# A change to a kernel

A Trainium2 kernel in Tile for eight cores. Each change is traced through the code before it is run; then its result is given, and at the end why.

## The inputs

From the reference program:

~~~python
kernel_name = 'mk_adaln_d1_jaxref_r8_2bd802'
~~~

The reference program's inputs, by name, type and shape, before any split over the cores:

~~~text
L0_attn_x: bfloat16 [8, 512, 128]
L0_attn_Wqkv: bfloat16 [384, 128]
L0_attn_bqkv: bfloat16 [384]
L0_attn_Wout: bfloat16 [128, 128]
L0_attn_bout: bfloat16 [128]
L0_attn_gamma: bfloat16 [128]
L0_attn_beta: bfloat16 [128]
L0_ffn_ln1_w: bfloat16 [128]
L0_ffn_ln1_b: bfloat16 [128]
L0_ffn_w_qkv: bfloat16 [128, 384]
L0_ffn_w_proj: bfloat16 [128, 128]
L0_ffn_ln2_w: bfloat16 [128]
L0_ffn_ln2_b: bfloat16 [128]
L0_ffn_gate_w: bfloat16 [128, 8]
L0_ffn_gate_b: bfloat16 [8]
L0_ffn_w1: bfloat16 [8, 128, 512]
L0_ffn_w2: bfloat16 [8, 512, 128]
L0_c: bfloat16 [8, 128]
L0_wmod: bfloat16 [128, 768]
~~~

## The kernel

This version passes the check below. Parts that the changes do not touch are left out, as marked.

~~~python
# ... lines 1 to 3 stand in the diff
from concourse import mybir
F32 = mybir.dt.float32
BF = mybir.dt.bfloat16
FH = mybir.dt.float16
U32 = mybir.dt.uint32
A = mybir.AluOpType
AF = mybir.ActivationFunctionType
PSUM = bass.MemoryType.PSUM
P = 128
NT = 4
# ... lines 14 to 25 stand in the diff
    def __getitem__(self, k):
        return self.t[k]
class Sched:
    JOINT = ("exp", "tanh")
    OUT = {"pe": 0.2, "act": 0.19, "dve": 0.14, "pool": 0.09}
    def __init__(self, pools):
# ... lines 32 to 43 stand in the diff
                pred.update(lastw.get(k, ()))
                readers.setdefault(k, []).append(o["i"])
            for k in o["w"]:
                if k in self.JOINT:
                    lastw.setdefault(k, []).append(o["i"])
                else:
                    pred.update(lastw.get(k, ()))
                    pred.update(readers.get(k, ()))
# ... lines 52 to 135 stand in the diff
def _consts():
    ident = np.eye(P, dtype=np.float32)
    causal = np.triu(np.ones((64, 64), np.float32))
    causal = np.concatenate([causal, causal], axis=0)
    m16 = (np.arange(P)[:, None] // HE == np.arange(H)[None, :]).astype(np.float32)
    hm = np.repeat(m16.reshape(P, 4, 4).sum(1), P, axis=1)
    bd = np.repeat(m16, HE + 1, axis=1)
    code = np.concatenate([ident * (e + 1) - 1 for e in range(NE)], axis=1)
    iota8 = np.tile(np.arange(NE, dtype=np.float32), (P, 1))
# ... lines 145 to 150 stand in the diff
    e2[0, :, HE] = hi
    e2[1, :, HE] = eps - np.float32(hi)
# ... lines 153 to 159 stand in the diff
    I = {k[3:]: v for k, v in ins.items()}
    x, c = I["attn_x"], I["c"]
    tabs = [nc.inline_tensor(t, name=n) for t, n in zip(_consts(), ("t_id", "t_sel", "t_mask", "t_code"))]
    from contextlib import ExitStack
    with ExitStack() as st:
        cp = st.enter_context(tc.tile_pool(name="cp", bufs=1))
        wk = st.enter_context(tc.tile_pool(name="wk", bufs=NT))
        sp = st.enter_context(tc.tile_pool(name="sp", bufs=1, space=PSUM))
        mp = st.enter_context(tc.tile_pool(name="mp", bufs=1, space=PSUM))
        sch = Sched({"m": (mp, 4), "s": (sp, 2)})
        op, ptile = sch.op, sch.ptile
        def load(shape, dt, name, src, eng=nc.sync):
            t = cp.tile(shape, dt, name=name)
            eng.dma_start(out=t[:], in_=src)
            return t
        def row(v, r=1):
            return v[:].rearrange("(r d) -> r d", r=r)
# ... lines 177 to 182 stand in the diff
        ccol = load([P, 1], BF, "ccol", col(c[0]), nc.scalar)
        wmod = load([P, 6 * P], BF, "wmod", I["wmod"][:], nc.scalar)
# ... lines 185 to 194 stand in the diff
        nc.sync.dma_start(out=lncol[:, 0:1], in_=col(I["ffn_ln1_w"]))
        nc.sync.dma_start(out=lncol[:, 1:2], in_=col(I["ffn_ln1_b"]))
        w2qkv = load([P, 3 * P], BF, "w2qkv", I["ffn_w_qkv"][:])
        wproj = load([P, P], BF, "wproj", I["ffn_w_proj"][:])
        nc.sync.dma_start(out=vecb[0:1, :], in_=row(I["ffn_ln2_w"]))
        nc.sync.dma_start(out=vecb[1:2, :], in_=row(I["ffn_ln2_b"]))
        nc.sync.dma_start(out=vecb[2:3, 0:NE], in_=row(I["ffn_gate_b"]))
        gw = load([P, NE], BF, "gw", I["ffn_gate_w"][:])
        codes = load([P, NE + NE * P], FH, "codes", tabs[3][:])
        w1 = load([P, NE, 512], BF, "w1", I["ffn_w1"].rearrange("e d h -> d e h"))
# ... lines 205 to 218 stand in the diff
        bd = masks[:, 576:576 + 144]
        iota8 = codes[:, 0:NE]
        code = codes[:, NE:NE + NE * P]
        nhalf = cp.tile([P, 4], F32, name="nhalf")
        nc.gpsimd.memset(nhalf[:], -0.5)
        V, G, S, T = nc.vector, nc.gpsimd, nc.scalar, nc.tensor
        th = cp.tile([P, 1], F32, name="th")
        sc = cp.tile([P, 1], FH, name="sc")
        wT = cp.tile([P, 3, P], BF, name="wT")
        mods = cp.tile([P, 2], F32, name="mods")
        scb = cp.tile([P, P], FH, name="scb")
        lncf = cp.tile([P, 2], F32, name="lncf")
        mb = cp.tile([P, 4, P], F32, name="mb")
        gg = cp.tile([P, 2, P], F32, name="gg")
# ... lines 233 to 236 left out
        xb = cp.tile([P, NT, P], F32, name="xb")
# ... lines 238 to 240 left out
        wo2 = cp.tile([P, 2, P], FH, name="wo2")
# ... lines 242 to 244 left out
        bo2 = cp.tile([1, 2, P], FH, name="bo2")
        def setup():
            op("act", 0.1, lambda: S.activation(th[:], ccol[:], AF.Tanh, scale=0.5), ["ccol"], ["th"])
            op("dve", 0.07, lambda: V.scalar_tensor_tensor(out=sc[:], in0=th[:], scalar=1.0, in1=ccol[:], op0=A.add, op1=A.mult), ["th", "ccol"], ["sc"])
            wp = ptile("m", [P, 3, P])
            def f():
                for j in range(3):
                    T.matmul(wp[:, j, :], wq_n[:, j, :], ident, start=(j == 0), stop=(j == 2))
            op("pe", 0.6, f, ["wq_n", "ident"], [wp])
            op("act", 0.37, lambda: S.copy(wT[:], wp[:]), [wp], ["wT"])
            mo_ = ptile("m", [P, 2])
            def f():
                for j in range(2):
                    T.matmul(mo_[:, j:j + 1], wmod[:, j * P:(j + 1) * P], sc[:], start=(j == 0), stop=(j == 1))
            op("pe", 0.2, f, ["wmod", "sc"], [mo_])
            def f():
                V.tensor_scalar(out=mods[:, 0:1], in0=mo_[:, 0:1], scalar1=0.5, scalar2=None, op0=A.mult)
                V.tensor_scalar(out=mods[:, 1:2], in0=mo_[:, 1:2], scalar1=0.5, scalar2=1.0, op0=A.mult, op1=A.add)
            op("dve", 0.13, f, [mo_], ["mods"])
            op("pool", 0.23, lambda: G.tensor_copy(out=scb[:], in_=sc[:, 0:1].to_broadcast([P, P])), ["sc"], ["scb"])
            mbp = ptile("m", [P, 4, P])
            op("pe", 0.53, lambda: T.matmul(mbp[:], scb[:], wmod[:, 2 * P:6 * P], start=True, stop=True), ["scb", "wmod"], [mbp])
            op("act", 0.48, lambda: S.activation(mb[:], mbp[:], AF.Copy, scale=0.5), [mbp], ["mb"])
            def clamp(k, src):
                nm = f"g{k}"
                op("pool", 0.3, lambda: G.tensor_scalar(out=sg[:, k, :], in0=src, scalar1=0.0, scalar2=2.0, op0=A.is_ge, op1=A.mult), ["mb"], ["s" + nm])
                op("pool", 0.26, lambda: G.tensor_scalar(out=sg[:, k, :], in0=sg[:, k, :], scalar1=-1.0, scalar2=1.0, op0=A.add, op1=A.mult), ["s" + nm], ["s" + nm])
                op("pool", 0.4, lambda: G.tensor_tensor(out=gg[:, k, :], in0=sg[:, k, :], in1=src, op=A.mult), ["s" + nm, "mb"], [nm])
                op("pool", 0.26, lambda: G.tensor_scalar(out=gg[:, k, :], in0=gg[:, k, :], scalar1=0.25, scalar2=None, op0=A.max), [nm], [nm])
                op("pool", 0.4, lambda: G.tensor_tensor(out=gg[:, k, :], in0=sg[:, k, :], in1=gg[:, k, :], op=A.mult), ["s" + nm, nm], [nm])
            clamp(0, mb[:, 0, :])
# ... lines 276 to 283 stand in the diff
            op("pe", 0.22, lambda: T.matmul(wop[:], wo_n[:], ident, start=True, stop=True), ["wo_n", "ident"], [wop])
            def f():
                V.tensor_reduce(out=wsum[:, 0:1], in_=wop[:], axis=mybir.AxisListType.X, op=A.add)
                V.tensor_reduce(out=bsum[:, 0:1], in_=va[0:1, 2, :], axis=mybir.AxisListType.X, op=A.add)
                V.tensor_scalar(out=wsum[:, 1:2], in0=wsum[:, 0:1], scalar1=1.0 / P, scalar2=None, op0=A.mult)
                V.tensor_scalar(out=bsum[:, 1:2], in0=bsum[:, 0:1], scalar1=1.0 / P, scalar2=None, op0=A.mult)
                V.tensor_scalar(out=wof[:], in0=wop[:], scalar1=wsum[:, 1:2], scalar2=None, op0=A.subtract)
                V.tensor_scalar(out=bof[:], in0=va[0:1, 2, :], scalar1=bsum[:, 1:2], scalar2=None, op0=A.subtract)
            op("dve", 1.05, f, [wop, "va"], ["wof"])
            op("pool", 0.23, lambda: G.tensor_copy(out=wo2[:, 0, :], in_=wof[:]), ["wof"], ["wo2"])
            op("pool", 0.41, lambda: G.tensor_tensor(out=wo2[:, 1, :], in0=wof[:], in1=gam[:], op=A.mult), ["wof", "gam"], ["wo2"])
            op("pool", 0.23, lambda: G.tensor_copy(out=bo2[:, 0, :], in_=bof[:]), ["wof"], ["wo2"])
            op("pool", 0.41, lambda: G.tensor_tensor(out=bo2[:, 1, :], in0=bof[:], in1=gam[0:1, :], op=A.mult), ["wof", "gam"], ["wo2"])
            op("pool", 0.41, lambda: G.tensor_tensor(out=gbe[:], in0=gg[:, 0, :], in1=va[:, 1, :], op=A.mult), ["g0", "va"], ["gbe"])
            for i in range(NT):
                op("pool", 0.38, lambda i=i: G.tensor_tensor(out=xb[:, i, :], in0=xt[:, i, :], in1=gbe[:], op=A.add), ["xt", "gbe"], [f"xb{i}"])
                if i == 0:
                    op("pool", 0.26, lambda: G.tensor_scalar(out=cb1[:], in0=mb[:, 2, :], scalar1=1.0, scalar2=1.0, op0=A.add, op1=A.mult), ["mb"], ["cb1"])
                    op("pool", 0.13, lambda: G.tensor_copy(out=lncf[:], in_=lncol[:]), ["lncol"], ["lncf"])
            vbp = ptile("m", [P, 2, P])
            def f():
                for k, r in enumerate(("ln2w", "ln2b")):
                    T.matmul(vbp[:, k, :], sel(r), vecb[:], start=(k == 0), stop=(k == 1))
            op("pe", 0.4, f, ["vecb", "sel"], [vbp])
            op("act", 0.27, lambda: S.copy(vb[:], vbp[:]), [vbp], ["vb"])
            clamp(1, mb[:, 3, :])
        def rstd(tag, src_keys, stat, scale=None, eps=1e-5):
            ve = wk.tile([P, 1], F32, name="ve" + tag)
            rs = wk.tile([P, 1], F32, name="rs" + tag)
            if scale is None:
                op("pool", 0.175, lambda: G.tensor_scalar(out=ve[:], in0=stat, scalar1=eps, scalar2=None, op0=A.add), src_keys, [ve.name])
            else:
                op("pool", 0.175, lambda: G.tensor_scalar(out=ve[:], in0=stat, scalar1=scale, scalar2=eps, op0=A.mult, op1=A.add), src_keys, [ve.name])
            op("pool", 0.505, lambda: G.tensor_tensor(out=rs[:], in0=ve[:], in1=nhalf[:, 0:1], op=A.pow), [ve.name], [rs.name])
            return rs[:], rs.name
        def ln_stats(tag, keys, src):
            s6 = wk.tile([P, 6], F32, name="s6" + tag)
            mv = wk.tile([P, 2], F32, name="mv" + tag)
            op("dve", 0.2, lambda: V.bn_stats(out=s6[:], in_=src()), keys, [s6.name])
            op("dve", 0.075, lambda: V.bn_aggr(out=mv[:], in_=s6[:]), [s6.name], [mv.name])
            rs, rk = rstd(tag, [mv.name], mv[:, 1:2])
            return mv[:, 0:1], mv.name, rs, rk
        hT = cp.tile([P, NT, P], FH, name="hT")
        qk = cp.tile([P, NT, 2, P], FH, name="qk")
        vones = cp.tile([P, NT, H, 9], FH, name="vones")
        nc.gpsimd.memset(vones[:, :, :, 8:9], 1.0)
        v2 = cp.tile([P, NT, H, 9], FH, name="v2")
        nc.gpsimd.memset(v2[:, :, :, 8:9], 1.0)
        ktok = cp.tile([P, NT, P], FH, name="ktok")
        x1 = cp.tile([P, NT, P], F32, name="x1")
        h2h = cp.tile([P, NT, P], FH, name="h2h")
        q2 = cp.tile([P, NT, P], FH, name="q2")
        k2m = cp.tile([P, NT, 4, P], FH, name="k2m")
        kr = cp.tile([P, 2], F32, name="kr")
# ... lines 338 to 344 stand in the diff
            mu, mk, rs, rk = ln_stats("x", ["xt"], lambda: xt[:, i, :])
# ... lines 346 to 374 stand in the diff
                sps = ptile("s", [P, 2, 8, 64])
                def f(half=half, sps=sps):
                    for s in range(2):
                        for j in range(4):
                            for g2 in range(2):
# ... lines 380 to 386 stand in the diff
            ss = [1] if i == 0 else [0, 1]
            kv = ptile("m", [P, 2, 144])
            def f():
# ... lines 390 to 396 stand in the diff
            av = ptile("m", [P, H, 9])
            for half in range(2):
                def f(half=half):
                    avf = av[:].rearrange("p h f -> p (h f)")
                    if half == 0:
                        T.matmul(avf, ones2, epsr, start=True, stop=False)
                        for s in ss:
                            T.matmul(avf[64 * s:64 * s + 64], qk[:, i, 0, 64 * s:64 * s + 64], kvs[:, s, :], start=False, stop=False)
                    for s in range(2):
# ... lines 406 to 425 stand in the diff
            rs1, rk1 = rstd("o", ["ssq" + n], ssq[:], scale=1.0 / P)
            op("dve", 0.263, lambda: V.scalar_tensor_tensor(out=x1[:, i, :], in0=ops_[:, 1, :], scalar=rs1, in1=xb[:, i, :], op0=A.mult, op1=A.add), [ops_, rk1, "xb" + n], ["x1" + n])
            mu2, mk2, rs2, rk2 = ln_stats("1", ["x1" + n], lambda: x1[:, i, :])
            t2 = wk.tile([P, P], F32, name="t2")
            op("dve", 0.263, lambda: V.scalar_tensor_tensor(out=t2[:], in0=x1[:, i, :], scalar=mu2, in1=cb1[:], op0=A.subtract, op1=A.mult), ["x1" + n, mk2, "cb1"], ["t2" + n])
            op("dve", 0.263, lambda: V.scalar_tensor_tensor(out=h2h[:, i, :], in0=t2[:], scalar=rs2, in1=mb[:, 1, :], op0=A.mult, op1=A.add), ["t2" + n, rk2, "mb"], ["h2h" + n])
            mu3, mk3, rs3, rk3 = ln_stats("2", ["h2h" + n], lambda: h2h[:, i, :])
            hh = wk.tile([P, P], FH, name="hh")
# ... lines 434 to 447 stand in the diff
                op("dve", 0.07, lambda: V.tensor_scalar(out=kr[:, 0:1], in0=ksum[:], scalar1=1.0 / P, scalar2=None, op0=A.mult), ["ksum"], ["kr"])
            kc = wk.tile([P, P], FH, name="kc")
            op("dve", 0.258, lambda: V.tensor_scalar(out=kc[:], in0=qp[:, 1, :], scalar1=kr[:, 0:1], scalar2=None, op0=A.subtract), [qp, "kr"], ["kc" + n])
            op("act", 0.158, lambda: S.copy(q2[:, i, :], qp[:, 0, :]), [qp], ["q2" + n])
            op("dve", 0.335, lambda: V.tensor_tensor(out=k2m[:, i], in0=kc[:, None, :].to_broadcast([P, 4, P]), in1=hmd, op=A.mult), ["kc" + n, "masks"], ["k2m" + n])
            op("act", 0.158, lambda: S.copy(v2[:, i, :, 0:8], qp[:, 2, :].rearrange("p (h f) -> p h f", h=H)), [qp], ["v2" + n])
        def block(kt, qt):
            sch.tile = qt
            for half in range(2):
                sps = ptile("s", [P, 2, 4, P])
                def f(half=half, sps=sps):
                    for j in range(4):
# ... lines 460 to 466 stand in the diff
        def stage_b(i, cc):
            sch.tile = i
            n = str(i)
            native = i >= 1
            acc = ptile("m", [P, H, 9])
            for part in (range(3), range(3, 4)):
                def f(part=part):
# ... lines 474 to 493 stand in the diff
            xn = wk.tile([P, P], FH, name="xn")
# ... lines 495 to 507 stand in the diff
            dg = wk.tile([P, NE, P], FH, name="dg")
            xm = wk.tile([P, NE, P], FH, name="xm")
            op("dve", 0.13, lambda: V.max(out=mx[:], in_=lg[:]), [lg], ["mx" + n])
            op("dve", 0.13, lambda: V.max_index(out=ix[:], in_max=mx[:], in_values=lg[:]), [lg, "mx" + n], ["ix" + n])
# ... lines 512 to 518 stand in the diff
                    op("act", 0.478, lambda xmp=xmp: S.copy(xm[:, 4:8, :], xmp[:]), [xmp], [f"xm{n}1"])
            op("dve", 0.07, lambda: V.tensor_scalar(out=oh[:], in0=iota8, scalar1=ix[:, 0:1], scalar2=1.0 if native else 0.5, op0=A.is_equal, op1=A.mult), ["ix" + n, "codes"], ["oh" + n])
            hp = ptile("m", [P, 4, P])
            def f():
# ... lines 523 to 529 stand in the diff
            else:
                sq = wk.tile([P, 4, P], F32, name="sq", bufs=1)
                op("act", 0.478, lambda: S.activation(sq[:], hp[:], AF.Square), [hp], ["sq" + n])
                op("dve", 0.6, lambda: V.scalar_tensor_tensor(out=sq[:], in0=sq[:], scalar=1.0 / 0.044715, in1=hp[:], op0=A.add, op1=A.mult), ["sq" + n, hp], ["sq" + n])
                op("act", 0.52, lambda: S.activation(sq[:], sq[:], AF.Tanh, scale=0.044715 * 0.7978845608028654), ["sq" + n], ["sq" + n, "tanh"])
                op("dve", 0.6, lambda: V.scalar_tensor_tensor(out=g[:], in0=sq[:], scalar=1.0, in1=hp[:], op0=A.add, op1=A.mult), ["sq" + n, hp], ["g" + n])
            ym = wk.tile([P, NE, P], BF, name="ym")
            for hf in range(2):
                yq = ptile("m", [P, 4, P])
# ... lines 539 to 545 stand in the diff
                    op("act", 0.478, lambda yq=yq: S.activation(ym[:, 4:8, :], yq[:], AF.Copy, scale=1.0 if native else 0.5), [yq], [f"ym{n}1"])
            mo = ptile("m", [P, P])
            def f():
                T.matmul(mo[:], aT[:], wproj[:], start=True, stop=False)
# ... lines 550 to 556 stand in the diff
            def f():
                cc.remote_dma_broadcast_einops(every[:, i], fin[:, i, :], remote_sem=cc.sems[i], repeat="R p f -> S p R f")
                cc.wait_inc(cc.sems[i], 16, acquire=[every[:, i]])
                nc.sync.dma_start(out=out[:, i * P:(i + 1) * P, :].rearrange("r p d -> p r d"), in_=every[:, i])
            op("pool", 1.5, f, ["fin" + n], ["out" + n])
        with tc.collective(replica_groups=[list(range(8))], shared_outs=[every[:]], sems=NT) as cc:
            setup()
            for i in range(NT):
                stage_a(i)
            for n in range(NT):
                for kt, qt in [(k, n) for k in range(n + 1)] + [(n, q) for q in range(n)]:
                    block(kt, qt)
            for i in range(NT):
                stage_b(i, cc)
            with tc.manual_schedule():
                sch.run()
~~~

## The check

Each version is built for the chip and then run in the instruction-level simulator with its race detector on. The run must end, and the outputs must be finite and agree with the reference within bounds. A version can fail by a data race, a semaphore race, a deadlock, NaN or inf, wrong values, a read of memory that it has not written, or a refusal by the build. The simulator fills memory that was never written with NaN and refuses most reads of bytes that still belong to an earlier tile. Tile gives a tile its slot at its first write; tiles of one tag take their slots in the order in which the code first writes them, while other ready work may be reordered; a deadlock over slots is found when the kernel is built.

## Change 1, to the kernel above

~~~diff
--- before.py
+++ after.py
@@ -1,3 +1,4 @@
+import random
 import numpy as np
 import concourse.bass as bass
 import concourse.tile as tile
@@ -14,12 +15,14 @@
 H = 16
 HE = 8
 NE = 8
-ROWS_A = ["bq", "bk", "bv", "bout", "gamma", "beta"]
+ROWS_A = ["bq", "bk", "bv", "one", "eps", "eps2"]
 ROWS_B = ["ln2w", "ln2b", "gate_b"]
-RI = {n: i for rows in (ROWS_A, ROWS_B) for i, n in enumerate(rows)}
+ROWS_C = ["bout", "gamma", "beta"]
+RI = {n: i for rows in (ROWS_A, ROWS_B, ROWS_C) for i, n in enumerate(rows)}
 NR = len(ROWS_A)
 SHIFT = 72.0
-TILE_BIAS = 4.0
+TILE_BIAS = 2.0
+TICK, TICK0 = 3.4133, 1.6
 class PTile:
     def __init__(self, pool, shape, dt):
         self.pool, self.shape, self.dt, self.t = pool, shape, dt, None
@@ -32,12 +35,11 @@
         self.pools, self.ops, self.avail, self.tile = pools, [], {}, 0
     def ptile(self, pool, shape, dt=F32):
         return PTile(pool, shape, dt)
-    def op(self, eng, dur, fn, r=(), w=()):
-        self.ops.append(dict(eng=eng, dur=dur, fn=fn, r=list(r), w=list(w), tile=self.tile, i=len(self.ops)))
-    def run(self):
+    def op(self, eng, dur, fn, r=(), w=(), cols=0, fixed=False):
+        self.ops.append(dict(eng=eng, dur=dur, fn=fn, r=list(r), w=list(w), tile=self.tile, i=len(self.ops), cols=cols, fixed=fixed))
+    def prepare(self):
         ops = self.ops
-        lastw, readers = {}, {}
-        users = {}
+        lastw, readers, users = {}, {}, {}
         for o in ops:
             pred = set()
             for k in o["r"]:
@@ -52,84 +54,126 @@
                     lastw[k] = [o["i"]]
                     readers[k] = []
             pred.discard(o["i"])
-            for k in set(x for x in o["r"] + o["w"] if isinstance(x, PTile)):
+            o["ps"] = set(x for x in o["r"] + o["w"] if isinstance(x, PTile))
+            for k in o["ps"]:
                 users.setdefault(k, []).append(o["i"])
+            o["new"] = [k for k in o["w"] if isinstance(k, PTile) and users[k] == [o["i"]]]
             o["pred"] = pred
             o["t0"] = max([self.avail.get(k, 0.0) for k in o["r"] if isinstance(k, str)] + [0.0])
-        succ = [[] for _ in ops]
+        self.users = users
+        self.succ = [[] for _ in ops]
         for o in ops:
             for p in o["pred"]:
-                succ[p].append(o["i"])
-        cpl = [0.0] * len(ops)
+                self.succ[p].append((o["i"], self.OUT[ops[p]["eng"]] if ops[p]["eng"] != o["eng"] or o["eng"] == "dve" else 0.0))
+        self.cpl = [0.0] * len(ops)
         for o in reversed(ops):
             i = o["i"]
-            cpl[i] = o["dur"] + max([cpl[j] + self.OUT[o["eng"]] for j in succ[i]] + [0.0])
-        prio = [cpl[o["i"]] - TILE_BIAS * o["tile"] for o in ops]
+            self.cpl[i] = o["dur"] + max([self.cpl[j] + lat for j, lat in self.succ[i]] + [0.0])
+    def plan(self, extra=None):
+        ops = self.ops
+        prio = [self.cpl[o["i"]] - TILE_BIAS * o["tile"] for o in ops]
+        if extra:
+            prio = [p + e for p, e in zip(prio, extra)]
         npred = [len(o["pred"]) for o in ops]
-        fin = [None] * len(ops)
-        ready = {o["i"]: o["t0"] for o in ops if not o["pred"]}
-        free = dict.fromkeys(("pe", "act", "dve", "pool"), 0.0)
+        rt = [o["t0"] for o in ops]
+        ready = {e: [] for e in ("pe", "act", "dve", "pool")}
+        for o in ops:
+            if not o["pred"]:
+                ready[o["eng"]].append(o["i"])
+        free = dict.fromkeys(ready, 0.0)
         slots = {p: [0.0] * n for p, (_, n) in self.pools.items()}
-        where = {}
-        left = {k: len(v) for k, v in users.items()}
-        order = []
-        def slot(o):
-            t = 0.0
-            for k in o["w"]:
-                if isinstance(k, PTile) and k not in where:
-                    av = [x for x in slots[k.pool] if x is not None]
-                    if not av:
-                        return None
-                    t = max(t, min(av))
-            return t
+        where, start, order = {}, [0.0] * len(ops), []
+        left = {k: len(v) for k, v in self.users.items()}
+        ticks = {}
+        end = 0.0
         while len(order) < len(ops):
             best = None
-            for e in free:
+            for e, lst in ready.items():
                 cand = []
-                for i, t in ready.items():
-                    if ops[i]["eng"] == e:
-                        s = slot(ops[i])
-                        if s is not None:
-                            cand.append((max(t, s), i))
+                for i in lst:
+                    t = rt[i]
+                    for k in ops[i]["new"]:
+                        av = [x for x in slots[k.pool] if x is not None]
+                        t = max(t, min(av)) if av else None
+                        if t is None:
+                            break
+                    if t is not None:
+                        cand.append((t, i))
                 if not cand:
                     continue
                 te = max(free[e], min(cand)[0])
-                pick = max((prio[i], -i) for t, i in cand if t <= te + 0.02)
-                i = -pick[1]
-                key = (te, -pick[0], i)
+                p, i = max((prio[i], -i) for t, i in cand if t <= te + 0.02)
+                key = (te, -p, -i)
                 if best is None or key < best:
                     best = key
             if best is None:
-                raise RuntimeError(str([(k.pool, k.shape, [(ops[u]['eng'], ops[u]['r'], ops[u]['tile'], npred[u], u in ready) for u in users[k] if fin[u] is None]) for k in where if left[k]] + [ops[i]['w'] for i in ready]))
+                return 1e9, None, None, None
             te, _, i = best
             o = ops[i]
-            for k in o["w"]:
-                if isinstance(k, PTile) and k not in where:
-                    av = [(x, n) for n, x in enumerate(slots[k.pool]) if x is not None]
-                    where[k] = min(av)[1]
-                    slots[k.pool][where[k]] = None
-            o["start"] = te
-            end = te + o["dur"]
-            free[o["eng"]] = end
-            fin[i] = end
-            del ready[i]
+            for k in o["new"]:
+                where[k] = min((x, n) for n, x in enumerate(slots[k.pool]) if x is not None)[1]
+                slots[k.pool][where[k]] = None
+            dur = o["dur"]
+            if o["eng"] == "pe":
+                tick = int((te + TICK0) / TICK)
+                if not o["fixed"] and ticks.get(tick - 1, 0) >= 3060:
+                    dur *= 0.62 if ticks.get(tick - 2, 0) >= 3060 else 0.5
+                tick = int((te + dur / 2 + TICK0) / TICK)
+                ticks[tick] = ticks.get(tick, 0) + o["cols"]
+            o["rdur"] = dur
+            start[i] = te
+            fin = te + dur
+            end = max(end, fin)
+            free[o["eng"]] = fin
+            ready[o["eng"]].remove(i)
             order.append(i)
-            for k in set(x for x in o["r"] + o["w"] if isinstance(x, PTile)):
+            for k in o["ps"]:
                 left[k] -= 1
                 if left[k] == 0:
-                    slots[k.pool][where[k]] = end + 0.1
-            for j in succ[i]:
+                    slots[k.pool][where[k]] = fin + 0.1
+            for j, lat in self.succ[i]:
                 npred[j] -= 1
+                rt[j] = max(rt[j], fin + lat)
                 if npred[j] == 0:
-                    ready[j] = max([ops[j]["t0"]] + [fin[p] + (self.OUT[ops[p]["eng"]] if ops[p]["eng"] != ops[j]["eng"] or ops[j]["eng"] == "dve" else 0.0) for p in ops[j]["pred"]])
+                    ready[ops[j]["eng"]].append(j)
+        return end, order, where, start
+    def search(self, rounds, seed=1):
+        rnd = random.Random(seed)
+        n = len(self.ops)
+        best, ex = self.plan()[0], [0.0] * n
+        for _ in range(rounds):
+            new = list(ex)
+            kind = rnd.random()
+            if kind < 0.3:
+                for i in rnd.sample(range(n), 4):
+                    new[i] += rnd.gauss(0, 6)
+            elif kind < 0.65:
+                a = rnd.randrange(n)
+                d = rnd.gauss(0, 5)
+                for i in range(a, min(n, a + rnd.randrange(2, 40))):
+                    new[i] += d
+            else:
+                t, e, d = rnd.randrange(NT), rnd.choice(("pe", "act", "dve", "pool")), rnd.gauss(0, 3)
+                for o in self.ops:
+                    if o["tile"] == t and o["eng"] == e:
+                        new[o["i"]] += d
+            v = self.plan(new)[0]
+            if v <= best:
+                best, ex = v, new
+        return best, ex
+    def run(self, rounds=0):
+        self.prepare()
+        _, ex = self.search(rounds) if rounds else (0, None)
+        end, order, where, start = self.plan(ex)
+        ops, users = self.ops, self.users
+        for i in order:
+            ops[i]["start"] = start[i]
         for i in order:
             o = ops[i]
-            for k in o["w"]:
-                if isinstance(k, PTile) and k.t is None:
-                    pool = self.pools[k.pool][0]
-                    k.t = pool.tile(k.shape, k.dt, name=f"{k.pool}{where[k]}")
+            for k in o["new"]:
+                k.t = self.pools[k.pool][0].tile(k.shape, k.dt, name=f"{k.pool}{where[k]}")
             o["fn"]()
-        self.end = max(fin)
+        self.end = end
 def input_shard_spec():
     ax = ("core_a", "core_b", "hbm")
     return {"L0_attn_x": (ax, None, None), "L0_c": (ax, None)}
@@ -145,6 +189,13 @@
     sel = np.zeros((NR, NR, P), np.float32)
     for r in range(NR):
         sel[r, r] = 1
+    e1 = np.float32(1e-4)
+    seq = np.zeros((NR, 2, P), np.float32)
+    for k in range(2):
+        seq[k, k] = 1
+        seq[3, k] = 1
+        seq[4, k] = np.float16(e1)
+        seq[5, k] = e1 - np.float32(np.float16(e1))
     eps = np.float32(1e-4 * 8 ** 0.5)
     hi = np.float16(eps)
     e2 = np.zeros((NR, H, HE + 1), np.float32)
@@ -153,7 +204,7 @@
     ones2 = np.zeros((NR, P), np.float32)
     ones2[0:2] = 1
     f = lambda *t: np.concatenate(t, axis=1).astype(np.float16)
-    return f(ident), f(sel.reshape(NR, -1), e2.reshape(NR, -1), ones2), f(causal, hm, bd), f(iota8, code)
+    return f(ident), f(sel.reshape(NR, -1), e2.reshape(NR, -1), ones2, seq.reshape(NR, -1)), f(causal, hm, bd), f(iota8, code)
 def kernel(tc, ins, outs):
     nc = tc.nc
     out = outs[0]
@@ -177,6 +228,8 @@
         def col(v):
             return v.rearrange("(p o) -> p o", o=1)
         veca = cp.tile([len(ROWS_A), P], BF, name="veca")
+        vecc = cp.tile([len(ROWS_C), P], BF, name="vecc")
+        nc.gpsimd.memset(veca[:], 1.0)
         vecb = cp.tile([len(ROWS_B), P], BF, name="vecb")
         nc.gpsimd.memset(vecb[:], 0.0)
         xt = load([P, NT, P], BF, "xt", x[0].rearrange("(t p) d -> p t d", p=P))
@@ -185,10 +238,10 @@
         ident_t = load([P, P], FH, "ident", tabs[0][:])
         wq_n = load([P, 3, P], BF, "wq_n", I["attn_Wqkv"].rearrange("(j p) d -> p j d", p=P))
         nc.sync.dma_start(out=veca[0:3, :], in_=row(I["attn_bqkv"], 3))
-        nc.sync.dma_start(out=veca[3:4, :], in_=row(I["attn_bout"]))
-        nc.sync.dma_start(out=veca[4:5, :], in_=row(I["attn_gamma"]))
-        nc.sync.dma_start(out=veca[5:6, :], in_=row(I["attn_beta"]))
-        sel_t = load([NR, NR * P + 144 + P], FH, "sel_t", tabs[1][:])
+        sel_t = load([NR, NR * P + 144 + P + 2 * P], FH, "sel_t", tabs[1][:])
+        nc.sync.dma_start(out=vecc[0:1, :], in_=row(I["attn_bout"]))
+        nc.sync.dma_start(out=vecc[1:2, :], in_=row(I["attn_gamma"]))
+        nc.sync.dma_start(out=vecc[2:3, :], in_=row(I["attn_beta"]))
         wo_n = load([P, P], BF, "wo_n", I["attn_Wout"][:])
         masks = load([P, P * 4 + 64 + 144], FH, "masks", tabs[2][:])
         lncol = cp.tile([P, 2], BF, name="lncol")
@@ -205,14 +258,15 @@
         w2 = cp.tile([P, 4, NE, P], BF, name="w2")
         for cc_ in range(4):
             nc.sync.dma_start(out=w2[:, cc_], in_=I["ffn_w2"][:, cc_ * P:(cc_ + 1) * P, :].rearrange("e p d -> p e d"))
-        sch.avail.update({"xt": 2.9, "ccol": 3.3, "wmod": 4.2, "ident": 3.4, "wq_n": 4.3, "veca": 6.0, "sel": 6.5,
+        sch.avail.update({"xt": 2.9, "ccol": 3.3, "wmod": 4.2, "ident": 3.4, "wq_n": 4.3, "veca": 5.2, "sel": 5.6, "vecc": 6.6,
                           "wo_n": 7.0, "masks": 7.6, "lncol": 8.5, "w2qkv": 9.0, "wproj": 9.5, "vecb": 11.0, "codes": 12.0,
                           "w1": 16.0, "w2": 20.0})
         ident = ident_t[:]
         def sel(r, n=P):
-            k = len(ROWS_A) if r in ROWS_A else len(ROWS_B)
+            k = next(len(rows) for rows in (ROWS_A, ROWS_B, ROWS_C) if r in rows)
             return sel_t[0:k, RI[r] * P:RI[r] * P + n]
         epsr = sel_t[0:2, NR * P:NR * P + 144]
+        seq = sel_t[:, NR * P + 144 + P:]
         ones2 = sel_t[0:2, NR * P + 144:NR * P + 144 + P]
         causal = masks[:, 0:64]
         hmd = masks[:, 64:64 + 512].rearrange("p (j t) -> p j t", j=4)
@@ -276,8 +330,8 @@
             vap = ptile("m", [P, 3, P])
             def f():
                 for k, r in enumerate(("gamma", "beta", "bout")):
-                    T.matmul(vap[:, k, :], sel(r), veca[:], start=(k == 0), stop=(k == 2))
-            op("pe", 0.6, f, ["veca", "sel"], [vap])
+                    T.matmul(vap[:, k, :], sel(r), vecc[:], start=(k == 0), stop=(k == 2))
+            op("pe", 0.6, f, ["vecc", "sel"], [vap])
             op("act", 0.37, lambda: S.copy(va[:], vap[:]), [vap], ["va"])
             op("pool", 0.41, lambda: G.tensor_tensor(out=gam[:], in0=gg[:, 0, :], in1=va[:, 0, :], op=A.mult), ["g0", "va"], ["gam"])
             wop = ptile("m", [P, P])
@@ -338,7 +392,6 @@
         pt = cp.tile([P, NT, NT, H, P], BF, name="pt")
         fin = cp.tile([P, NT, P], BF, name="fin")
         every = cp.tile([P, NT, 8, P], BF, name="every")
-        C = 1.7
         def stage_a(i):
             sch.tile = i
             n = str(i)
@@ -346,29 +399,28 @@
             xh = wk.tile([P, P], FH, name="xh")
             op("dve", 0.223, lambda: V.tensor_scalar(out=xh[:], in0=xt[:, i, :], scalar1=mu, scalar2=rs, op0=A.subtract, op1=A.mult), ["xt", mk, rk], ["xh" + n])
             xT = ptile("m", [P, P], FH)
-            op("pe", 0.11 * C, lambda: T.transpose(xT[:], xh[:], ident), ["xh" + n, "ident"], [xT])
+            op("pe", 0.11, lambda: T.transpose(xT[:], xh[:], ident), ["xh" + n, "ident"], [xT], cols=128)
             op("act", 0.344, lambda: S.activation(hT[:, i, :], xT[:], AF.Identity, scale=mods[:, 1:2], bias=mods[:, 0:1]), [xT, "mods"], ["hT" + n])
             qkp = ptile("m", [P, 3, P])
             def f():
-                for j, r in enumerate(("bq", "bk")):
-                    T.matmul(qkp[:, j, :], veca[:], sel(r), start=(j == 0), stop=False)
+                for j in range(2):
+                    T.matmul(qkp[:, j, :], veca[:], seq[:, j * P:(j + 1) * P], start=(j == 0), stop=False)
                 T.matmul(qkp[:, 2, :], sel("bv"), veca[:], start=False, stop=False)
-            op("pe", 0.35 * C, f, ["veca", "sel", "xh" + n], [qkp])
+            op("pe", 0.43, f, ["veca", "sel", "xh" + n], [qkp], cols=18)
             def f():
                 for j in range(2):
                     T.matmul(qkp[:, j, :], wT[:, j, :], hT[:, i, :], start=False, stop=False)
                 T.matmul(qkp[:, 2, :], hT[:, i, :], wT[:, 2, :], start=False, stop=True)
-            op("pe", 0.35 * C, f, ["wT", "hT" + n], [qkp])
+            op("pe", 0.33, f, ["wT", "hT" + n], [qkp], cols=384)
             ee = wk.tile([P, 2, P], F32, name="ee")
-            rr = wk.tile([P, 2, P], F32, name="rr")
-            op("act", 0.264, lambda: S.activation(ee[:], qkp[:, 0:2, :], AF.Exp), [qkp], ["ee" + n])
-            op("dve", 0.331, lambda: V.tensor_scalar(out=rr[:], in0=qkp[:, 0:2, :], scalar1=0.0, scalar2=1e-4, op0=A.max, op1=A.add), [qkp], ["rr" + n])
+            op("act", 0.264, lambda: S.activation(ee[:], qkp[:, 0:2, :], AF.Exp, bias=-1.0001), [qkp], ["ee" + n])
             op("act", 0.158, lambda: S.copy(vones[:, i, :, 0:8], qkp[:, 2, :].rearrange("p (h f) -> p h f", h=H)), [qkp], ["vones" + n])
-            op("dve", 0.335, lambda: V.scalar_tensor_tensor(out=qk[:, i], in0=ee[:], scalar=1.0, in1=rr[:], op0=A.min, op1=A.add), ["ee" + n, "rr" + n], ["qk" + n])
+            op("dve", 0.2, lambda: V.tensor_scalar(out=ee[:], in0=ee[:], scalar1=1.0, scalar2=1e-4, op0=A.min, op1=A.add), ["ee" + n], ["ee" + n])
+            op("dve", 0.331, lambda: V.tensor_tensor(out=qk[:, i], in0=ee[:], in1=qkp[:, 0:2, :], op=A.max), ["ee" + n, qkp], ["qk" + n])
             km = wk.tile([P, 4, P], FH, name="km")
             op("dve", 0.335, lambda: V.tensor_tensor(out=km[:], in0=qk[:, i, 1, None, :].to_broadcast([P, 4, P]), in1=hmd, op=A.mult), ["qk" + n, "masks"], ["km" + n])
             kT = ptile("m", [P, P], FH)
-            op("pe", 0.11 * C, lambda: T.transpose(kT[:], qk[:, i, 1, :], ident), ["qk" + n], [kT])
+            op("pe", 0.11, lambda: T.transpose(kT[:], qk[:, i, 1, :], ident), ["qk" + n], [kT], cols=128)
             op("act", 0.158, lambda: S.copy(ktok[:, i, :], kT[:]), [kT], ["ktok" + n])
             am = wk.tile([P, 4, 4, 64], BF, name="am", bufs=3)
             for half in range(2):
@@ -380,7 +432,7 @@
                                 g = 2 * half + g2
                                 T.matmul(sps[64 * s:64 * s + 64, g2, j, :], km[32 * g:32 * g + 32, j, 64 * s:64 * s + 64],
                                          qk[32 * g:32 * g + 32, i, 0, 64 * s:64 * s + 64], start=True, stop=True)
-                op("pe", 0.3 * C, f, ["km" + n, "qk" + n], [sps])
+                op("pe", 0.3, f, ["km" + n, "qk" + n], [sps], cols=256)
                 op("dve", 0.602, lambda half=half, sps=sps: V.tensor_tensor(
                     out=am[:, 2 * half:2 * half + 2], in0=sps[:, :, 0:4, :],
                     in1=causal[:, None, None, :].to_broadcast([P, 2, 4, 64]), op=A.mult), [sps, "masks"], [f"am{n}{half}"])
@@ -390,7 +442,7 @@
                 for t in range(i):
                     T.matmul(kv[:], ktok[:, t, :], vones[:, t].rearrange("p h f -> p (h f)")[:, None, :].to_broadcast([P, 2, 144]), start=(t == 0), stop=False)
                 T.matmul(kv[:, 1, :], ktok[0:64, i, :], vones[0:64, i].rearrange("p h f -> p (h f)"), start=(i == 0), stop=True)
-            op("pe", (0.13 + 0.2 * i) * C, f, [f"ktok{t}" for t in range(i + 1)] + [f"vones{t}" for t in range(i + 1)], [kv])
+            op("pe", 0.23 + 0.3 * i, f, [f"ktok{t}" for t in range(i + 1)] + [f"vones{t}" for t in range(i + 1)], [kv])
             kvs = wk.tile([P, 2, 144], BF, name="kvs")
             op("dve", 0.369 if i else 0.22, lambda: V.tensor_tensor(out=kvs[:, ss[0]:2, :], in0=kv[:, ss[0]:2, :], in1=bd[:, None, :].to_broadcast([P, len(ss), 144]), op=A.mult),
                [kv, "masks"], ["kvs" + n])
@@ -406,20 +458,20 @@
                         r = slice(64 * s, 64 * s + 64)
                         for h in range(8 * half, 8 * half + 8):
                             T.matmul(av[r, h, :], am[r, h // 4, h % 4, :], vones[r, i, h, :], start=False, stop=(h == H - 1))
-                op("pe", (0.8 if half == 0 else 0.5) * C, f, [f"am{n}{half}", "vones" + n, "qk" + n, "kvs" + n, "sel"], [av])
+                op("pe", 0.95 if half == 0 else 0.43, f, [f"am{n}{half}", "vones" + n, "qk" + n, "kvs" + n, "sel"], [av])
             den = wk.tile([P, H], F32, name="dena")
             ao = wk.tile([P, H, HE], FH, name="aoa")
             op("dve", 0.165, lambda: V.reciprocal(out=den[:], in_=av[:, :, 8]), [av], ["dena" + n])
             op("dve", 0.202, lambda: V.tensor_tensor(out=ao[:], in0=av[:, :, 0:8], in1=den[:, :, None].to_broadcast([P, H, HE]), op=A.mult), [av, "dena" + n], ["aoa" + n])
             aTp = ptile("m", [P, P], FH)
             aT = wk.tile([P, P], FH, name="aTa")
-            op("pe", 0.11 * C, lambda: T.transpose(aTp[:], ao[:].rearrange("p h f -> p (h f)"), ident), ["aoa" + n], [aTp])
+            op("pe", 0.11, lambda: T.transpose(aTp[:], ao[:].rearrange("p h f -> p (h f)"), ident), ["aoa" + n], [aTp], cols=128)
             op("act", 0.158, lambda: S.copy(aT[:], aTp[:]), [aTp], ["aTa" + n])
             ops_ = ptile("m", [P, 2, P])
             def f():
                 T.matmul(ops_[:], sel_t[0:1, NR * P + 144:NR * P + 144 + P], bo2[:], start=True, stop=False)
                 T.matmul(ops_[:], aT[:], wo2[:], start=False, stop=True)
-            op("pe", 0.35 * C, f, ["aTa" + n, "wo2", "sel"], [ops_])
+            op("pe", 0.43, f, ["aTa" + n, "wo2", "sel"], [ops_], cols=256)
             jk = wk.tile([P, P], FH, name="jk")
             ssq = wk.tile([P, 1], F32, name="ssq")
             op("act", 0.251, lambda: S.activation(jk[:], ops_[:, 0, :], AF.Square, accum_out=ssq[:]), [ops_], ["ssq" + n])
@@ -434,14 +486,14 @@
             op("dve", 0.223, lambda: V.tensor_scalar(out=hh[:], in0=h2h[:, i, :], scalar1=mu3, scalar2=rs3, op0=A.subtract, op1=A.mult), ["h2h" + n, mk3, rk3], ["hh" + n])
             hhT = ptile("m", [P, P], FH)
             xnT = wk.tile([P, P], FH, name="xnT")
-            op("pe", 0.11 * C, lambda: T.transpose(hhT[:], hh[:], ident), ["hh" + n], [hhT])
+            op("pe", 0.11, lambda: T.transpose(hhT[:], hh[:], ident), ["hh" + n], [hhT], cols=128)
             op("act", 0.344, lambda: S.activation(xnT[:], hhT[:], AF.Identity, scale=lncf[:, 0:1], bias=lncf[:, 1:2]), [hhT, "lncf"], ["xnT" + n])
             qp = ptile("m", [P, 3, P])
             def f():
                 T.matmul(qp[:, 1, :], w2qkv[:, P:2 * P], xnT[:], start=True, stop=False)
                 T.matmul(qp[:, 0, :], w2qkv[:, 0:P], xnT[:], start=False, stop=False)
                 T.matmul(qp[:, 2, :], xnT[:], w2qkv[:, 2 * P:3 * P], start=False, stop=True)
-            op("pe", 0.35 * C, f, ["xnT" + n, "w2qkv"], [qp])
+            op("pe", 0.33, f, ["xnT" + n, "w2qkv"], [qp], cols=384)
             if i == 0:
                 ksum = wk.tile([P, 1], F32, name="ksum", bufs=1)
                 op("dve", 0.198, lambda: V.tensor_reduce(out=ksum[:], in_=qp[:, 1, :], axis=mybir.AxisListType.X, op=A.add), [qp], ["ksum"])
@@ -460,7 +512,7 @@
                         for g2 in range(2):
                             g = half * 2 + g2
                             T.matmul(sps[:, g2, j, :], k2m[32 * g:32 * g + 32, kt, j, :], q2[32 * g:32 * g + 32, qt, :], start=True, stop=True)
-                op("pe", 0.3, f, [f"k2m{kt}", f"q2{qt}"], [sps])
+                op("pe", 0.44, f, [f"k2m{kt}", f"q2{qt}"], [sps], cols=256)
                 op("act", 0.904, lambda half=half, sps=sps: S.activation(
                     pt[:, qt, kt, 8 * half:8 * half + 8, :], sps[:].rearrange("p a b q -> p (a b) q"), AF.Exp, bias=-SHIFT, scale=8 ** -0.5),
                     [sps], [f"pt{qt}{kt}{half}", "exp"])
@@ -474,20 +526,20 @@
                     for kt in part:
                         for h in range(H):
                             T.matmul(acc[:, h, :], pt[:, i, kt, h, :], v2[:, kt, h, :], start=(kt == 0 and h == 0), stop=(kt == NT - 1 and h == H - 1))
-                op("pe", 0.42 * len(part), f, [f"pt{n}{kt}{hf}" for kt in part for hf in range(2)] + [f"v2{kt}" for kt in part], [acc])
+                op("pe", 0.465 * len(part), f, [f"pt{n}{kt}{hf}" for kt in part for hf in range(2)] + [f"v2{kt}" for kt in part], [acc], cols=144 * len(part), fixed=True)
             den = wk.tile([P, H], F32, name="denb")
             ao = wk.tile([P, H, HE], FH, name="aob")
             op("dve", 0.165, lambda: V.reciprocal(out=den[:], in_=acc[:, :, 8]), [acc], ["denb" + n])
             op("dve", 0.202, lambda: V.tensor_tensor(out=ao[:], in0=acc[:, :, 0:8], in1=den[:, :, None].to_broadcast([P, H, HE]), op=A.mult), [acc, "denb" + n], ["aob" + n])
             aTp = ptile("m", [P, P], FH)
             aT = wk.tile([P, P], FH, name="aTb")
-            op("pe", 0.11, lambda: T.transpose(aTp[:], ao[:].rearrange("p h f -> p (h f)"), ident), ["aob" + n], [aTp])
+            op("pe", 0.11, lambda: T.transpose(aTp[:], ao[:].rearrange("p h f -> p (h f)"), ident), ["aob" + n], [aTp], cols=128)
             op("dve", 0.198, lambda: V.tensor_copy(out=aT[:], in_=aTp[:]), [aTp], ["aTb" + n])
             h3 = ptile("m", [P, P])
             def f():
                 T.matmul(h3[:], ident, h2h[:, i, :], start=True, stop=False)
                 T.matmul(h3[:], aT[:], wproj[:], start=False, stop=True)
-            op("pe", 0.25, f, ["h2h" + n, "aTb" + n, "wproj"], [h3])
+            op("pe", 0.25, f, ["h2h" + n, "aTb" + n, "wproj"], [h3], cols=256)
             mu, mk, rs, rk = ln_stats("3", [h3], lambda: h3[:])
             t3 = wk.tile([P, P], F32, name="t3")
             op("dve", 0.263, lambda: V.scalar_tensor_tensor(out=t3[:], in0=h3[:], scalar=mu, in1=vb[:, 0, :], op0=A.subtract, op1=A.mult), [h3, mk, "vb"], ["t3" + n])
@@ -495,13 +547,13 @@
             op("dve", 0.263, lambda: V.scalar_tensor_tensor(out=xn[:], in0=t3[:], scalar=rs, in1=vb[:, 1, :], op0=A.mult, op1=A.add), ["t3" + n, rk, "vb"], ["xn" + n])
             xTp = ptile("m", [P, P], FH)
             xT = wk.tile([P, P], FH, name="xT3")
-            op("pe", 0.11, lambda: T.transpose(xTp[:], xn[:], ident), ["xn" + n], [xTp])
+            op("pe", 0.11, lambda: T.transpose(xTp[:], xn[:], ident), ["xn" + n], [xTp], cols=128)
             op("dve", 0.198, lambda: V.tensor_copy(out=xT[:], in_=xTp[:]), [xTp], ["xT3" + n])
             lg = ptile("m", [P, NE])
             def f():
                 T.matmul(lg[:], sel("gate_b"), vecb[:, 0:NE], start=True, stop=False)
                 T.matmul(lg[:], xT[:], gw[:], start=False, stop=True)
-            op("pe", 0.2, f, ["xT3" + n, "vecb", "sel"], [lg])
+            op("pe", 0.2, f, ["xT3" + n, "vecb", "sel"], [lg], cols=8)
             mx = wk.tile([P, 8], F32, name="mx")
             ix = wk.tile([P, 8], U32, name="ix")
             oh = wk.tile([P, NE], F32, name="oh")
@@ -512,7 +564,7 @@
             op("dve", 0.39, lambda: V.tensor_scalar(out=dg[:].rearrange("p e t -> p (e t)"), in0=code, scalar1=ix[:, 0:1], scalar2=None, op0=A.is_equal), ["ix" + n, "codes"], ["dg" + n])
             for hf in range(2):
                 xmp = ptile("m", [P, 4, P])
-                op("pe", 0.27, lambda hf=hf, xmp=xmp: T.matmul(xmp[:], xn[:], dg[:, 4 * hf:4 * hf + 4, :], start=True, stop=True), ["xn" + n, "dg" + n], [xmp])
+                op("pe", 0.43, lambda hf=hf, xmp=xmp: T.matmul(xmp[:], xn[:], dg[:, 4 * hf:4 * hf + 4, :], start=True, stop=True), ["xn" + n, "dg" + n], [xmp], cols=512)
                 if hf == 0:
                     op("dve", 0.602, lambda xmp=xmp: V.tensor_copy(out=xm[:, 0:4, :], in_=xmp[:]), [xmp], [f"xm{n}0"])
                 else:
@@ -523,7 +575,7 @@
                 for ch in range(4):
                     for e in range(NE):
                         T.matmul(hp[:, ch, :], w1[:, e, ch * P:(ch + 1) * P], xm[:, e, :], start=(ch == 0 and e == 0), stop=(ch == 3 and e == NE - 1))
-            op("pe", 2.15, f, [f"xm{n}0", f"xm{n}1", "w1"], [hp])
+            op("pe", 3.41, f, [f"xm{n}0", f"xm{n}1", "w1"], [hp], cols=4096)
             g = wk.tile([P, 4, P], BF, name="g")
             if native:
                 op("act", 0.478, lambda: S.activation(g[:], hp[:], AF.Gelu_apprx_tanh), [hp, "exp", "tanh"], ["g" + n])
@@ -539,7 +591,7 @@
                 def f(hf=hf, yq=yq):
                     for ch in range(4):
                         T.matmul(yq[:], g[:, ch, :], w2[:, ch, 4 * hf:4 * hf + 4, :], start=(ch == 0), stop=(ch == 3))
-                op("pe", 1.05, f, ["g" + n, "w2"], [yq])
+                op("pe", 1.7, f, ["g" + n, "w2"], [yq], cols=2048)
                 if hf == 0:
                     op("dve", 0.602, lambda yq=yq: V.tensor_tensor(out=ym[:, 0:4, :], in0=yq[:], in1=oh[:, 0:4, None].to_broadcast([P, 4, P]), op=A.mult), [yq, "oh" + n], [f"ym{n}0"])
                 else:
@@ -550,7 +602,7 @@
                 T.matmul(mo[:], ident, h2h[:, i, :], start=False, stop=False)
                 for e in range(NE):
                     T.matmul(mo[:], ident if e < 4 else dg[:, e, :], ym[:, e, :], start=False, stop=(e == NE - 1))
-            op("pe", 0.7, f, [f"ym{n}0", f"ym{n}1", "dg" + n, "h2h" + n, "aTb" + n, "wproj"], [mo])
+            op("pe", 1.07, f, [f"ym{n}0", f"ym{n}1", "dg" + n, "h2h" + n, "aTb" + n, "wproj"], [mo], cols=1280)
             t4 = wk.tile([P, P], F32, name="t4")
             op("dve", 0.2, lambda: V.tensor_tensor(out=t4[:], in0=mo[:], in1=gg[:, 1, :], op=A.mult), [mo, "g1"], ["t4" + n])
             op("dve", 0.2, lambda: V.tensor_tensor(out=fin[:, i, :], in0=t4[:], in1=x1[:, i, :], op=A.add), ["t4" + n, "x1" + n], ["fin" + n])
~~~

### Trace

**Step 1. The hunks in order.**
- Row lists: ROWS_A becomes bq, bk, bv, one, eps, eps2, ROWS_C takes bout, gamma and beta, and NR stays 6. TILE_BIAS goes from 4 to 2; TICK constants are added.
- Sched: `run` is split into `prepare`, `plan`, `search` and `run`, with `new` and `ps` per op.
- `_consts`: adds `seq` [6, 2, 128] to the t_sel table.
- Loads: `vecc` [3, 128] BF, memset of `veca` to 1.0, wider `sel_t`, new `avail` values.
- `sel` picks k from three lists, a `seq` view is added, and `vap` reads `vecc`.
- stage_a: bias matmuls use `seq`; `rr` goes; `ee` is updated in place; `qk` becomes a max. C is removed.
- Remaining hunks: durations, `cols` and `fixed` only.

**Step 2. Does the wider table match its tile?**
The host concatenates 6*128 = 768, 144, 128 and 2*128 = 256, giving 1296 columns. `sel_t` is `NR * P + 144 + P + 2 * P` = 1296. `ones2` ends at 1040 and `seq` starts at `NR * P + 144 + P` = 1040. The offsets agree.

**Step 3. Are all bytes of the row tiles written?**
`nc.gpsimd.memset(veca[:], 1.0)` covers partitions 0 to 5, and the DMA then overwrites rows 0 to 2. Both write one Tile-tracked tile, so the overlap is ordered. Rows 3 to 5 remain 1.0. `vecc` has three rows, each loaded by its own DMA. The scheduler emits its matmuls after these loads.

**Step 4. Do the selectors pick the right rows?**
For "beta", RI is 2 and k is 3, giving `sel_t[0:3, 256:384]` against `vecc` [3, 128]: row 2 is one, hence beta. "bout" has RI 0 and lands in `va[:, 2]`, which `bof` reads. "bv" has k = 6 and RI 2 against `veca`; the rows of ones meet zeros. "gate_b" has k = 3 and RI 2. No printed use of a moved row still reads `veca`.

**Step 5. Is the new feature map equal to the old one?**
`T.matmul(qkp[:, j, :], veca[:], seq[:, j * P:(j + 1) * P], start=(j == 0), stop=False)` gives sum over r of veca[r, m]*seq[r, n]. For j = 0 this is bq[m] + 1 + hi + lo; for j = 1 it is bk[m] plus the same. The fp16 remainder is off by less than 6e-8.

With y = x + 1.0001, `bias=-1.0001` gives exp(x). The in-place op gives min(exp(x), 1) + 1e-4.
- For x = 2: max(1.0001, 3.0001) = 3.0001, and the old form gave 1 + 2 + 1e-4.
- For x = -1: max(0.3680, 0.0001) = 0.3680, and the old form gave 0.3679 + 0.0001.

Since exp(x) is at least 1 + x, the max always picks the right branch. An overflow of exp is cut by the min. The map is the same up to rounding.

**Step 6. Are the operands legal?**
The max takes `ee` in SBUF and `qkp[:, 0:2, :]` in PSUM; the Trainium skill's PSUM page allows one PSUM tensor input to a VectorE instruction, and there is one. Its output is fp16 in SBUF. The matmul pairs a BF `veca` with an FH `seq`, as the `sel` pairing did before. A float Exp bias already occurs as `bias=-SHIFT`, so a second constant has the same form.

**Step 7. Does accumulation in `qkp` survive?**
Only the j = 0 bias matmul has start=True. The Trainium skill says such a matmul clears the bits of the whole bank on the quadrants it writes. The j = 1 and bv matmuls then overwrite clear columns, and the three data matmuls add. The tile is 3*128*4 = 1536 bytes, one bank.

**Step 8. Does the rewritten scheduler allocate each PTile exactly once, before use?**
`users[k] == [o["i"]]` is true only at the first user, in list order; every tile's first user writes it. Later users follow through `lastw` and `pred`. `k.t` is set from `new` just before `fn`. A slot becomes non-None only when `left[k] == 0`, so all users of the older tile precede the new tile in `order`. The key `(te, -p, -i)` has i already negated, so `best` unpacks the true index.

**Step 9. Can `plan` return None through lack of slots?**
`sch.run()` uses rounds = 0, so one plan decides. There are four "m" slots.
- Could four `qkp` tiles hold all of them while an xT is missing? xT and the bias op both need xh; xT has 0.11 + 0.2 + 0.344 + 0.19 = 0.844 before the shared matmul against 0.43, so it goes first, and its slot frees at the hT activation.
- Could four xT tiles wait on `mods`? mo_ is ready near 4.2 and wp near 4.3; the first xT needs stats and a 0.505 pow after 2.9, about 4.7.
- Could `acc` block stage_a(3)? Parts 0 to 2 allow acc0, acc1 and acc2 to be held; acc3 needs q2 of tile 3. One slot remains, and after xT, stage_a needs only one at a time.
- hp1 to hp3 may wait for "exp" and "tanh" with three slots held; tile 0 then needs one slot at a time, and exps use "s".

No closed cycle appears.

**Step 10. The unmodelled SBUF slots.**
`am` has `bufs=3` for four tiles, and the plan does not see this. With less tile bias, could am3's first write precede av0's reads? Masks arrive at 7.6, so am00 starts near 8.6. Two "s" slots and 0.602 per half put am3 after six halves, past 12. av0's second half can go near 10 with the highest priority on PE, since tile 3 carries -6. The margin is wide, though it is an estimate. Other stage tags have four buffers for four tiles, or one for a single trip.

**Step 11. Space and races.**
Removing `rr` frees 4*1024 bytes per partition; `vecc` and `seq` add under 1 KiB. The readers of `qkp` share a bank on ACT and DVE, and Tile orders same-bank pairs. The exchange at the end keeps its semaphores, one per tile, and the order is the same on every core.

**Step 12. Weighing.**
No fault was found. The riskiest new access is the max over `qkp` with its constant folded in by ones rows; the memset of `veca` and `seq[3, k] = 1` close it. The remaining doubt is the reordered schedule against `am`'s three slots. The forecast is that the version passes.

Verdict before the run: it passes the check (chance of passing: 86 in 100).

### Result

The version passed the check.

## Why change 1 passed

A near version produced NaN or inf:

~~~text
concourse.bass_interp.WorkerFailure: Worker process crashed during simulation: 1 (exit code 1)
Worker 1 raised bass_rust.NonfiniteError: ee_198 has 35 nonfinite elements, 0.1068115234375%
~~~

From that version to this one:

~~~diff
--- before.py
+++ after.py
@@ -413,8 +413,8 @@
                 T.matmul(qkp[:, 2, :], hT[:, i, :], wT[:, 2, :], start=False, stop=True)
             op("pe", 0.33, f, ["wT", "hT" + n], [qkp], cols=384)
-            ee = wk.tile([P, 2, P], FH, name="ee")
+            ee = wk.tile([P, 2, P], F32, name="ee")
             op("act", 0.264, lambda: S.activation(ee[:], qkp[:, 0:2, :], AF.Exp, bias=-1.0001), [qkp], ["ee" + n])
             op("act", 0.158, lambda: S.copy(vones[:, i, :, 0:8], qkp[:, 2, :].rearrange("p (h f) -> p h f", h=H)), [qkp], ["vones" + n])
-            op("dve", 0.13, lambda: V.tensor_scalar(out=ee[:], in0=ee[:], scalar1=1.0, scalar2=1e-4, op0=A.min, op1=A.add), ["ee" + n], ["ee" + n])
+            op("dve", 0.2, lambda: V.tensor_scalar(out=ee[:], in0=ee[:], scalar1=1.0, scalar2=1e-4, op0=A.min, op1=A.add), ["ee" + n], ["ee" + n])
             op("dve", 0.331, lambda: V.tensor_tensor(out=qk[:, i], in0=ee[:], in1=qkp[:, 0:2, :], op=A.max), ["ee" + n, qkp], ["qk" + n])
             km = wk.tile([P, 4, P], FH, name="km")
~~~

The change could most easily have broken at the Exp that fills `ee`. It exponentiates the whole unclamped projection, `AF.Exp, bias=-1.0001`, and only the next op applies `op0=A.min`. What keeps it finite is `ee = wk.tile([P, 2, P], F32, name="ee")`: fp32 holds exp(x) up to x of about 88, and the pass shows that these inputs stay below that.

The near version differs in that tile's dtype, `FH`, and in the planned duration of the in-place op, 0.13 against 0.2. Half precision ends at 65504, so exp(x) overflows from x of about 11.1. Its message names `ee_198` with 35 nonfinite elements. `ee` has 128*2*128 = 32768 elements, and 35/32768 is the printed 0.1068 per cent. The Exp's write is the one that puts an inf into `ee`, and the in-place min reads it there, though its result would be a finite value near 1.

The deciding rule comes from the message: a nonfinite value in an intermediate tile stops the run when a VectorE op such as this min reads it, even where that op would remove it. In the kernel before the change, `ee` was also F32, with an unclamped Exp of the same projection (no bias, since no 1.0001 was added) ahead of `op0=A.min`. Whether the chip would give right values with the half-precision tile was not run.

The trace in hindsight. Step 5 should have decided it, and one claim there, true of the value after the min, does not hold as a defence under this check: "An overflow of exp is cut by the min." The near run stopped on 35 nonfinite elements of `ee` although the same min followed. What closes the risk is the F32 tile, which the trace never weighed; step 12 named the max over `qkp` as riskiest instead. The algebra in step 5, the 1296 columns of step 2 and the 0.844 of step 9 recount correctly. Steps 9 and 10 rested on timing estimates; the pass settles the doubts over slots and over `am` with three buffers for this schedule.

To carry over. When a change narrows or reuses a tile that holds an unclamped Exp, check that tile's dtype against the largest input: this check rejects an inf in the intermediate even if a min follows.
